# A change to a kernel

A Trainium2 kernel in raw Bass. Each change is traced through the code before it is run; then its result is given, and at the end why.

## The inputs

From the reference program:

~~~python
kernel_name = 'mk_seq_postln_d4_jaxref_r8_5e3ff8'
~~~

The reference program's inputs, by name, type and shape:

~~~text
L0_attn_hidden_states: float32 [1, 1024, 512]
L0_attn_up_w: float32 [128, 512]
L0_attn_gate_w: float32 [128, 512]
L0_attn_local_point: float32 [128]
L0_attn_local_approx_output: float32 [512, 128]
L0_attn_fuse_weight: float32 [512, 128, 6]
L0_attn_discount_factor: float32 [6]
L0_attn_ffn_gate_w: float32 [1248, 512]
L0_attn_ffn_up_w: float32 [1248, 512]
L0_attn_ffn_down_w: float32 [512, 1248]
L0_ffn_W_org: float32 [512, 512]
L0_ffn_lora_down: float32 [8, 512, 64]
L0_ffn_lora_up: float32 [8, 64, 512]
L0_ffn_lora_keys: float32 [8, 128]
L0_ffn_Wq: float32 [128, 512]
L1_attn_weight_qkv: float32 [6144, 512]
L1_attn_weight_proj: float32 [512, 4096]
L1_ffn_gate_w: int32 [512, 1792]
L1_ffn_gate_z: int32 [4, 1792]
L1_ffn_gate_s: float32 [4, 1792]
L1_ffn_up_w: int32 [512, 1792]
L1_ffn_up_z: int32 [4, 1792]
L1_ffn_up_s: float32 [4, 1792]
L1_ffn_down_w: int32 [1792, 512]
L1_ffn_down_z: int32 [14, 512]
L1_ffn_down_s: float32 [14, 512]
L2_attn_Win: float32 [64, 512]
L2_attn_bin: float32 [64]
L2_attn_ln1_w: float32 [4, 64]
L2_attn_ln1_b: float32 [4, 64]
L2_attn_phz_re: float32 [4, 64]
L2_attn_phz_im: float32 [4, 64]
L2_attn_lc_re: float32 [4, 64]
L2_attn_lc_im: float32 [4, 64]
L2_attn_sc_lin: float32 [4, 64]
L2_attn_ln2_w: float32 [4, 64]
L2_attn_ln2_b: float32 [4, 64]
L2_attn_W1: float32 [4, 256, 64]
L2_attn_b1: float32 [4, 256]
L2_attn_W2: float32 [4, 64, 256]
L2_attn_b2: float32 [4, 64]
L2_attn_lnl_w: float32 [64]
L2_attn_lnl_b: float32 [64]
L2_attn_Wout: float32 [512, 64]
L2_attn_bout: float32 [512]
L2_ffn_W_base: float32 [512, 512]
L2_ffn_b_base: float32 [512]
L2_ffn_A: float32 [64, 512]
L2_ffn_B: float32 [512, 64]
L2_ffn_WL: float32 [64, 512]
L2_ffn_WR: float32 [512, 64]
L3_attn_wq_w: float32 [512, 512]
L3_attn_wq_b: float32 [512]
L3_attn_wk_w: float32 [16, 512]
L3_attn_wk_b: float32 [16]
L3_attn_wv_w: float32 [16, 512]
L3_attn_wv_b: float32 [16]
L3_attn_wo_w: float32 [512, 512]
L3_attn_wo_b: float32 [512]
L3_ffn_w_gate: int32 [1376, 512]
L3_ffn_w_up: int32 [1376, 512]
L3_ffn_w_down: int32 [512, 1376]
L3_ffn_scale_gate: float32 []
L3_ffn_scale_up: float32 []
L3_ffn_scale_down: float32 []
~~~

## The kernel

This version passes the check below. Parts that the changes do not touch are left out, as marked.

~~~python
from contextlib import ExitStack
import numpy as np
import concourse.bass as bass
from concourse import mybir
F32 = mybir.dt.float32
F32R = mybir.dt.float32r
BF16 = mybir.dt.bfloat16
I32 = mybir.dt.int32
ALU = mybir.AluOpType
ACT = mybir.ActivationFunctionType
AX = mybir.AxisListType
P = 128
TOK = 1024
DIM = 512
NT = TOK // P
KC = DIM // P
HALF = 512
# ... lines 18 to 20 left out
class Chip:
    def __init__(self, nc, ctx):
        self.nc, self.ctx = nc, ctx
        self.x_tok = self.sb("x_tok", [P, NT, DIM], F32)
        self.x_feat = self.sb("x_feat", [P, KC, TOK], F32)
        self.ident = self.sb("ident", [P, P], F32)
# ... lines 27 to 37 left out
        self.bank = [psum[:, i, :] for i in range(8)]
    def sb(self, name, shape, dt, ctx=None):
        return (ctx or self.ctx).enter_context(self.nc.sbuf_tensor(name, shape, dt))
    def sem(self, name):
        return self.ctx.enter_context(self.nc.semaphore(name))
class Tail:
    NAMES = ("out_ready", "out_taken", "ln_step", "var_ready", "std_ready", "normed", "transposed", "feat_ready")
    def __init__(self, chip, out_bank, tr_bank, last=False, sems=None):
        self.c, self.out_bank, self.tr_bank, self.last = chip, out_bank, tr_bank, last
        (self.out_ready, self.out_taken, self.ln_step, self.var_ready, self.std_ready, self.normed,
         self.transposed, self.feat_ready) = chip.tail_sems if sems is None else sems
        if sems is None:
# ... lines 50 to 53 left out
    def dve(self, dve, t, bias=None):
        c, nc = self.c, self.c.nc
        row = c.x_tok[:, t, :]
        def step(ins):
# ... lines 58 to 61 left out
        if bias is None:
            nc.vector.tensor_tensor(row, row, self.out_bank[t % 2][:, :], ALU.add).then_inc(self.out_taken, 1)
            dve.wait_ge(self.out_taken, self.base + t + 1)
        else:
            nc.vector.tensor_tensor(row, row, self.out_bank[t % 2][:, :], ALU.add).then_inc(self.out_taken, 1)
            dve.wait_ge(self.out_taken, self.base + t + 1)
            step(nc.vector.tensor_tensor(row, row, bias[:, :], ALU.add))
        step(nc.vector.bn_stats(c.stats[:, t, :], row))
        nc.vector.bn_aggr(c.mean_var[:, t, :], c.stats[:, t, :]).then_inc(self.var_ready, 1)
        dve.wait_ge(self.std_ready, self.base + t + 1)
        step(nc.vector.reciprocal(c.rstd[:, t:t + 1], c.std[:, t:t + 1]))
        nc.vector.tensor_scalar(row, row, c.mean_var[:, t, 0:1], c.rstd[:, t:t + 1],
                                ALU.subtract, ALU.mult).then_inc(self.normed, 1)
# ... lines 75 to 79 left out
    def act_copy(self, act, t):
# ... lines 81 to 83 left out
        nc.scalar.copy(c.x_feat[:, :, t * P:(t + 1) * P], src).then_inc(self.feat_ready, 1)
# ... lines 85 to 92 left out
    def pe(self, pe, t):
# ... lines 94 to 99 left out
        for k in range(KC):
            ins = nc.tensor.transpose(self.tr_bank[t % 2][:, k * P:(k + 1) * P],
                                      c.x_tok[:, t, k * P:(k + 1) * P], c.ident[:, :])
# ... lines 103 to 112 left out
def setup(c):
# ... lines 114 to 116 left out
    with nc.Block() as block:
        @block.gpsimd
        def _(pool):
            nc.gpsimd.memset(c.eps[:, :], EPS)
            nc.gpsimd.memset(c.ident[:, :], 0.0).then_inc(zeroed, 1)
            pool.wait_ge(zeroed, 1)
            nc.gpsimd.affine_select(out=c.ident[:, :], in_=c.ident[:, :], compare_op=ALU.not_equal, fill=1.0,
# ... lines 124 to 126 left out
class FfnFront:
    UP = 2 * KC * P
    def __init__(self, c, name, weights, zeros=None, scales=None, scale=None, down_too=True):
        self.c, self.scope, self.name = c, ExitStack(), name
        self.weights, self.zeros, self.scales, self.scale = weights, zeros, scales, scale
# ... lines 132 to 136 left out
        if zeros is not None:
# ... lines 138 to 140 left out
        if scale is not None:
            self.sc = c.sb(f"{name}_sc", [P, 3], F32, self.scope)
            self.scale_loaded = c.sem(f"{name}_scale_loaded")
    def load_tile(self, sp, f, slot):
        sp.dma_start(self.raw[:, slot, :], self.weights[f]).then_inc(self.loaded[slot], 16)
# ... lines 146 to 148 left out
    def load_first(self, sp):
        self.load_tile(sp, 0, 0)
        if self.zeros is not None:
            self.load_zeros_scales(sp, 0)
        if self.scale is not None:
            for i, one in enumerate(self.scale):
                sp.dma_start(self.sc[:, i:i + 1], one.partition_broadcast(P)).then_inc(self.scale_loaded, 16)
        self.load_tile(sp, 1, 1)
def swiglu(c, front, down=None, last=None, x_loaded=None, first_loads=None, extra_loads=None,
           extra_dve=None, extra_pe=None, extra_act=None, extra_split=None, table=None):
    nc = c.nc
    name, tiles, quantised = front.name, front.tiles, front.down_too
    zeros, scale = front.zeros, front.scale
# ... lines 162 to 164 left out
    with ExitStack() as own:
        def sb(n, shape, dt, scope=own):
            return c.sb(f"{name}_{n}", shape, dt, scope)
        def sem(n):
            return c.sem(f"{name}_{n}")
# ... lines 170 to 175 left out
        if zeros is not None:
            z_int, s_all, zs_loaded = front.z_int, front.s_all, front.zs_loaded
        if scale is not None:
            sc, scale_loaded = front.sc, front.scale_loaded
        part_size = 4 * per * P
        front_size = (2 if zeros is None else 4) * width
        up_size = 2 * KC * TOK + 4 * up_width + HALF + front_size + 3
        if zeros is not None:
# ... lines 184 to 208 left out
        if extra_split is not None:
# ... lines 210 to 216 left out
        if zeros is None:
# ... lines 218 to 221 left out
        g_bank, u_bank = c.bank[0:2], c.bank[2:4]
        tail = Tail(c, c.bank[4:6], c.bank[6:8], last is not None)
# ... lines 224 to 229 left out
        if zeros is not None:
            centred, zs_used = sem("centred"), sem("zs_used")
        if last is not None:
            stored = sem("stored")
        def split_h(engine, t, g, part):
# ... lines 235 to 242 left out
            else:
                engine.wait_ge(h_hi, base["h_hi"] + u + 1)
                nc.vector.tensor_tensor(part_h[:, g, 1, 0:n, :], src, part_h[:, g, 0, 0:n, :].bitcast(F32),
                                        ALU.subtract).then_inc(h_lo, 1)
        def split_w_down(engine, f, part, slot=None):
            src = w_down[:, f if slot is None else slot, :]
            if part == 0:
                nc.scalar.copy(wd(0, f), src).then_inc(wd_hi, 1)
            else:
                engine.wait_ge(wd_hi, base["wd_hi"] + f + 1)
                nc.vector.tensor_tensor(wd(1, f), src, wd(0, f).bitcast(F32),
                                        ALU.subtract).then_inc(wd_lo, 1)
        with nc.Block() as block:
            if table is not None:
                @block.gpsimd
                def _(pool):
# ... lines 259 to 261 left out
            def _(sp):
                if first_loads is not None:
                    first_loads(sp)
                    front.load_first(sp)
                def load(f, slot, first):
                    if not first:
                        sp.wait_ge(w_lo, base["w_lo"] + f - 1)
                        front.load_tile(sp, f, slot)
                    if zeros is not None and not (first and slot == 0):
                        sp.wait_ge(zs_used, f)
                        front.load_zeros_scales(sp, f)
                    if first and slot == 1 and extra_loads is not None:
                        extra_loads(sp)
                    if first and slot == 1 and not quantised:
                        sp.dma_start(w_down[:, :, :], down).then_inc(down_loaded, 16)
                each_tile(sp, tiles, load)
                if last is not None:
# ... lines 279 to 283 left out
            def _(pe):
                if extra_pe is not None:
                    extra_pe[0](pe)
                def first_half():
                    for n, (w_part, x_part) in enumerate(PASSES):
# ... lines 289 to 294 left out
                        for which, bank, done in ((0, g_bank, gate_done), (1, u_bank, up_done)):
                            for k in range(KC):
                                at = (which * KC + k) * P
                                ins = nc.tensor.matmul(bank[0][:, :], w_up[:, 0, w_part, at:at + P],
# ... lines 299 to 302 left out
                def gate_and_up(f, slot, first):
                    if first and slot == 0:
                        first_half()
                    pe.wait_ge(w_lo, base["w_lo"] + f + 1)
                    for half in range(1 if first and slot == 0 else 0, 2):
                        if first and slot == 0:
# ... lines 309 to 311 left out
                        for which, bank, done in ((0, g_bank, gate_done), (1, u_bank, up_done)):
                            for k in range(KC):
                                at = (which * KC + k) * P
                                for n, (w_part, x_part) in enumerate(PASSES):
                                    ins = nc.tensor.matmul(bank[half][:, :], w_up[:, slot, w_part, at:at + P],
# ... lines 317 to 320 left out
                for t in range(NT):
                    if t >= 2:
                        pe.wait_ge(tail.out_taken, tail.base + t - 1)
                    if extra_pe is not None:
                        extra_pe[1](pe, t, tail.out_bank[t % 2], w_split)
                    for g in range(2):
                        pe.wait_ge(h_lo, base["h_lo"] + 2 * t + g + 1)
                        for f in groups[g]:
                            if t == 0:
                                pe.wait_ge(wd_lo, base["wd_lo"] + f + 1)
                            for n, (h_part, w_part) in enumerate(PASSES):
                                ins = nc.tensor.matmul(tail.out_bank[t % 2][:, :],
                                                       part_h[:, g, h_part, f - groups[g].start, :],
                                                       wd(w_part, f),
                                                       start=f == 0 and n == 0 and extra_pe is None,
# ... lines 336 to 341 left out
            def _(act):
                def split_x(half):
                    cols = slice(half * HALF, (half + 1) * HALF)
                    if x_loaded is not None:
                        act.wait_ge(x_loaded[half], 16)
                    nc.scalar.copy(x[:, 0, :, cols], c.x_feat[:, :, cols]).then_inc(x_hi, 1)
                def split_w_up(f, slot, first):
                    if quantised:
                        act.wait_ge(dequantised, base["dequantised"] + f + 1)
                    else:
                        act.wait_ge(loaded[slot], base["loaded"][slot] + 8 * (f - slot) + 16)
                    if not first:
                        act.wait_ge(up_done, base["up_done"] + 2 * f - 2)
                    nc.scalar.copy(w_up[:, slot, 0, :], stage[:, slot, 0:up_width]).then_inc(w_hi, 1)
# ... lines 356 to 361 left out
                def tile(f, slot, first):
                    silu(f, first and slot == 0)
                    if early == tiles:
                        split_w_down(act, f, 0, slot)
                    split_w_up(f + 2, slot, False)
# ... lines 367 to 370 left out
                if extra_act is not None:
# ... lines 372 to 402 left out
                if table is not None:
                    act.wait_ge(table.half_ready, 1)
                split_h(act, 1, 0, 0)
                for t in range(NT):
                    if extra_split is not None:
# ... lines 408 to 419 left out
            def _(dve):
                if scale is not None:
                    dve.wait_ge(scale_loaded, 16 * len(scale))
                def split_x(half):
                    dve.wait_ge(x_hi, base["x_hi"] + half + 1)
                    cols = slice(half * HALF, (half + 1) * HALF)
                    nc.vector.tensor_tensor(x[:, 1, :, cols], c.x_feat[:, :, cols], x[:, 0, :, cols].bitcast(F32),
                                            ALU.subtract).then_inc(x_lo, 1)
                def split_w_up(f, slot, first):
                    if zeros is not None:
                        dve.wait_ge(loaded[slot], base["loaded"][slot] + 8 * (f - slot) + 16)
                        dve.wait_ge(zs_loaded, 32 * f + 32)
                        nc.vector.tensor_tensor(stage[:, slot, :], w_int[:, slot, :], z_int[:, :],
                                                ALU.subtract).then_inc(centred, 1)
                        dve.wait_ge(centred, f + 1)
                        nc.vector.tensor_tensor(stage[:, slot, 0:up_width], stage[:, slot, 0:up_width],
                                                s_all[:, 0:up_width], ALU.mult).then_inc(dequantised, 1)
                        nc.vector.tensor_tensor(w_down[:, f, :], stage[:, slot, up_width:width],
                                                s_all[:, up_width:width], ALU.mult).then_inc(zs_used, 1)
                    elif quantised:
                        dve.wait_ge(loaded[slot], base["loaded"][slot] + 8 * (f - slot) + 16)
                        if not first:
                            dve.wait_ge(wd_lo, base["wd_lo"] + f - 1)
                        nc.vector.tensor_scalar(w_down[:, slot, :], w_int[:, slot, up_width:width], sc[:, 2:3], None,
                                                ALU.mult)
                        for i in range(2):
                            at = slice(i * KC * P, (i + 1) * KC * P)
                            ins = nc.vector.tensor_scalar(stage[:, slot, at], w_int[:, slot, at], sc[:, i:i + 1],
                                                          None, ALU.mult)
                        ins.then_inc(dequantised, 1)
                    if first and slot == 0:
                        split_x(0)
                    dve.wait_ge(w_hi, base["w_hi"] + f + 1)
                    nc.vector.tensor_tensor(w_up[:, slot, 1, :], stage[:, slot, 0:up_width],
                                            w_up[:, slot, 0, :].bitcast(F32), ALU.subtract).then_inc(w_lo, 1)
# ... lines 455 to 457 left out
                        dve.wait_ge(up_done, base["up_done"] + 2 * f + half + 1)
                        nc.vector.tensor_tensor(hidden[:, f, half * HALF:(half + 1) * HALF], gate[:, :],
                                                u_bank[half][:, :], ALU.mult).then_inc(product, 1)
                def tile(f, slot, first):
                    multiply(f)
# ... lines 463 to 473 stand in the diff
                    multiply(tiles - 1)
                    for g in range(2):
                        split_h(dve, 0, g, 1)
                        for f in groups[g]:
                            split_w_down(dve, f, 1)
# ... lines 479 to 488 left out
                for t in range(NT):
                    if extra_split is not None:
# ... lines 491 to 496 left out
    for counter, times in (("x_hi", 2), ("x_lo", 2), ("w_hi", tiles), ("w_lo", tiles), ("gate_done", 2 * tiles),
# ... lines 498 to 500 left out
        base[counter] += times
    for slot in range(2):
        base["loaded"][slot] += 16 * len(range(slot, tiles, 2))
class SeriesSplit:
    TERMS, FIRST = 7, 2
    SIZE = 2 * TERMS * P
    def __init__(self, c, terms, w_fuse, spare):
        self.c, self.terms, self.w_fuse, self.spare = c, terms, w_fuse, spare
# ... lines 509 to 516 left out
    def act(self, act, t, w_split):
# ... lines 518 to 521 left out
        elif self.FIRST <= t < NT:
            if t > self.FIRST:
                act.wait_ge(self.used, t - self.FIRST)
            nc.scalar.copy(self.part[:, 0, :, :], self.terms[:, :, t * P:(t + 1) * P]).then_inc(self.high, 1)
    def dve(self, dve, t, w_split):
        nc = self.c.nc
        if t == self.FIRST - 1:
            dve.wait_ge(self.w_high, 1)
            for m in range(self.TERMS):
                ins = nc.vector.tensor_tensor(self.low_weight(w_split, m), self.w_fuse[:, m, :],
                                              w_split[:, m, :].bitcast(F32), ALU.subtract)
            ins.then_inc(self.w_low, 1)
        elif self.FIRST <= t < NT:
            dve.wait_ge(self.high, t - self.FIRST + 1)
            nc.vector.tensor_tensor(self.part[:, 1, :, :], self.terms[:, :, t * P:(t + 1) * P],
                                    self.part[:, 0, :, :].bitcast(F32), ALU.subtract).then_inc(self.low, 1)
    def products(self, pe, t, bank, w_split):
        pe.wait_ge(self.w_low, 1)
        pe.wait_ge(self.low, t - self.FIRST + 1)
        for m in range(self.TERMS):
            for n, (t_part, w_part) in enumerate(PASSES):
                w = self.low_weight(w_split, m) if w_part else self.high_weights(w_split)[:, m, :]
                ins = self.c.nc.tensor.matmul(bank[:, :], self.part[:, t_part, m, :], w,
                                              start=m == 0 and n == 0, stop=False)
        ins.then_inc(self.used, 1)
def gradient_ffn(c, a):
    nc = c.nc
    G, GRAD_ORDER_MIN, THD = 6, 4, 2.5
    with ExitStack() as own:
# ... lines 551 to 554 left out
        terms = sb("terms", [P, G + 1, TOK])
        w_fuse = sb("w_fuse", [P, G + 1, DIM])
        with ExitStack() as until_terms:
            delta, keep = c.sb("series_delta", [P, TOK], F32, until_terms), c.sb("series_keep", [P, TOK], F32, until_terms)
        spare = c.sb("series_spare", [P, 4, DIM], F32R, own)
        point, disc = sb("point", [P, 1]), sb("disc", [P, G])
        diff, ratio = sb("diff", [P, G]), sb("ratio", [P, G])
# ... lines 562 to 564 left out
        step, tok_loaded = c.sem("series_step"), c.sem("x_tok_loaded")
        x_loaded = [c.sem(f"x_loaded{half}") for half in range(2)]
        def stream(sp):
            sp.dma_start(w_proj[:, :, :, :], a["L0_proj"]).then_inc(proj_loaded, 16)
            for half in range(2):
                cols = slice(half * HALF, (half + 1) * HALF)
                sp.dma_start(c.x_feat[:, :, cols], a["x_feat"].rearrange("(k p) n -> p k n", p=P)[:, :, cols])\
                    .then_inc(x_loaded[half], 16)
        def loads(sp):
            sp.dma_start(point[:, :], a["L0_point"]).then_inc(small_loaded, 16)
            sp.dma_start(disc[:, :], a["L0_disc"].partition_broadcast(P)).then_inc(small_loaded, 16)
# ... lines 576 to 581 stand in the diff
                for which in range(2):
                    for k in range(KC):
                        ins = nc.tensor.matmul(c.bank[4 + 2 * which + half][:, :], w_proj[:, which, k, :],
                                               c.x_feat[:, k, half * HALF:(half + 1) * HALF],
                                               start=k == 0, stop=k == KC - 1)
            ins.then_inc(projected, 1)
        def series(pe, t, bank, w_split):
            if t >= split.FIRST:
                split.products(pe, t, bank, w_split)
                return
            if t == 0:
                pe.wait_ge(fuse_loaded, 16)
                pe.wait_ge(step, G + 5)
            for m in range(G + 1):
                nc.tensor.matmul(bank[:, :], terms[:, m, t * P:(t + 1) * P], w_fuse[:, m, :],
                                 start=m == 0, stop=False)
# ... lines 598 to 610 stand in the diff
            dve.wait_ge(projected, 1)
# ... lines 612 to 632 stand in the diff
    if t + tail.base >= 2:
        pe.wait_ge(tail.out_taken, tail.base + t - 1)
    for k in range(chunks):
        ins = nc.tensor.matmul(tail.out_bank[t % 2][:, :], c.x_feat[:, k, t * P:(t + 1) * P], w[:, k, :],
                               start=k == 0, stop=k == chunks - 1)
    ins.then_inc(tail.out_ready, 1)
def lora_then_single_key(c, a, load_ahead):
    nc = c.nc
    E, R, K = 8, 64, P
    RC = E * R // P
    KV, PER, SLOTS = 8, 4, 3
    with ExitStack() as own:
        def sb(n, shape):
            return c.sb(f"lora_{n}", shape, F32, own)
        def sem(n):
            return c.sem(f"lora_{n}")
        w_org, w_eff = sb("w_org", [P, KC, DIM]), sb("w_eff", [P, KC, DIM])
        down, up, up_c = sb("down", [P, RC, DIM]), sb("up", [P, RC, DIM]), sb("up_c", [P, RC, DIM])
        wq, keys = sb("wq", [P, KC, K]), sb("keys", [P, E])
        mean, q, q_wide = sb("mean", [P, KC]), sb("q", [P, 1]), sb("q_wide", [P, P])
        top, neg, e, total, inv, coeff = (sb("top", [P, 1]), sb("neg", [P, 1]), sb("e", [P, E]),
                                          sb("total", [P, 1]), sb("inv", [P, 1]), sb("coeff", [P, E]))
        ones, wide_sum = sb("ones", [P, P]), sb("wide_sum", [P, 2, TOK])
        wv, wo = sb("wv", [P, KV, DIM]), sb("wo", [P, SLOTS, PER, DIM])
        pair, wo_sum, w_values = sb("pair", [P, 2, DIM]), sb("wo_sum", [P, KV, DIM]), sb("w_values", [P, KC, DIM])
        tail = Tail(c, c.bank[4:6], c.bank[6:8])
        tail_values = Tail(c, c.bank[4:6], c.bank[6:8])
        wv_loaded, wo_loaded = sem("wv_loaded"), [sem(f"wo_loaded{g}") for g in range(SLOTS)]
        paired, summed, merged, values_ready = sem("paired"), sem("summed"), sem("merged"), sem("values_ready")
        w_loaded, org_loaded, q_loaded = sem("w_loaded"), sem("org_loaded"), sem("q_loaded")
        ones_ready, mean_ready, q_ready, wide_ready = sem("ones"), sem("mean"), sem("q"), sem("wide")
        scores_ready, top_ready, e_ready, coeff_ready = sem("scores"), sem("top"), sem("e"), sem("coeff")
        delta_ready, eff_ready, step, mean_by_act = sem("delta"), sem("eff"), sem("step"), sem("mean_by_act")
        COEFF_STEP = 6
        with nc.Block() as block:
            @block.sync
            def _(sp):
                sp.dma_start(wq[:, :, :], a["L0_wq"]).then_inc(q_loaded, 16)
                sp.dma_start(keys[:, :], a["L0_keys"]).then_inc(q_loaded, 16)
                sp.dma_start(up[:, :, :], a["L0_up"]).then_inc(w_loaded, 16)
# ... lines 673 to 680 left out
                    if g == SLOTS:
                        sp.dma_start(wv[:, :, :], a["L1_wv"]).then_inc(wv_loaded, 16)
                load_ahead(sp)
            @block.gpsimd
            def _(pool):
# ... lines 686 to 691 stand in the diff
                    ins = nc.tensor.matmul(c.bank[0][:, 0:1], wq[:, k, :], mean[:, k:k + 1],
                                           start=k == 0, stop=k == KC - 1)
                ins.then_inc(q_ready, 1)
# ... lines 695 to 707 stand in the diff
                    if t:
                        tail.pe(pe, t - 1)
                pe.wait_ge(wv_loaded, 16)
                for g in range(KV):
                    pe.wait_ge(summed, g + 1)
                    for i in range(KC):
                        ins = nc.tensor.matmul(c.bank[i][:, :], wv[:, g, i * P:(i + 1) * P], wo_sum[:, g, :],
# ... lines 715 to 728 left out
            def _(act):
                for k in range(2, KC):
                    nc.scalar.activation(wide_sum[:, k - 2, :], c.x_feat[:, k, :], ACT.Copy,
                                         accum_out=mean[:, k:k + 1]).then_inc(mean_by_act, 1)
                act.wait_ge(top_ready, 1)
                nc.scalar.activation(e[:, :], c.bank[1][:, 0:E], ACT.Exp, bias=neg[:, 0:1], scale=K ** -0.5)\
                    .then_inc(e_ready, 1)
# ... lines 736 to 744 stand in the diff
            @block.vector
            def _(dve):
                count = 0
                def then(ins):
                    nonlocal count
                    count += 1
                    ins.then_inc(step, 1)
                    dve.wait_ge(step, count)
                then(nc.vector.tensor_reduce(mean[:, 0:2], c.x_feat[:, 0:2, :], AX.X, ALU.add))
# ... lines 754 to 756 left out
                then(nc.vector.tensor_copy(q[:, :], c.bank[0][:, 0:1]))
# ... lines 758 to 760 left out
                then(nc.vector.tensor_reduce(top[:, :], c.bank[1][:, 0:E], AX.X, ALU.max))
                nc.vector.tensor_scalar(neg[:, :], top[:, :], -(K ** -0.5), None, ALU.mult).then_inc(top_ready, 1)
                dve.wait_ge(e_ready, 1)
                then(nc.vector.tensor_reduce(total[:, :], e[:, :], AX.X, ALU.add))
                then(nc.vector.reciprocal(inv[:, :], total[:, :]))
                then(nc.vector.tensor_scalar(coeff[:, :], e[:, :], inv[:, 0:1], None, ALU.mult))
# ... lines 767 to 775 stand in the diff
                        dve.wait_ge(summed, g)
                    nc.vector.tensor_tensor(pair[:, :, :], wo[:, g % SLOTS, 0:2, :], wo[:, g % SLOTS, 2:4, :],
                                            ALU.add).then_inc(paired, 1)
                    dve.wait_ge(paired, g + 1)
                    nc.vector.tensor_tensor(wo_sum[:, g, :], pair[:, 0, :], pair[:, 1, :], ALU.add)\
                        .then_inc(summed, 1)
                add_heads(0)
                dve.wait_ge(org_loaded, 16)
                for i in range(KC):
                    dve.wait_ge(delta_ready, i + 1)
                    nc.vector.tensor_tensor(w_eff[:, i, :], w_org[:, i, :], c.bank[i][:, :], ALU.add)\
# ... lines 787 to 795 left out
                for i in range(KC):
                    dve.wait_ge(merged, i + 1)
                    nc.vector.tensor_copy(w_values[:, i, :], c.bank[i][:, :]).then_inc(values_ready, 1)
# ... lines 799 to 815 left out
C_DIM, C_DEPTH, C_FF = 64, 4, 256
class Rotation:
    LEVELS = 10
    def __init__(self, c):
# ... lines 820 to 824 left out
        self.other, self.tmp = (c.x_feat[:, 2 * i:2 * i + 2, :].rearrange("p a (b n) -> p (a b) n", b=2)
# ... lines 826 to 830 left out
        self.loaded, self.step = c.sem("rot_loaded"), c.sem("rot_step")
# ... lines 832 to 842 left out
    def dve(self, dve):
        nc, small, par = self.c.nc, self.small, self.par
        count = 0
        def then(ins):
            nonlocal count
            count += 1
            ins.then_inc(self.turn_step, 1)
            dve.wait_ge(self.turn_step, count)
# ... lines 851 to 878 left out
        for n in range(1, self.LEVELS):
# ... lines 880 to 882 left out
            then(tt(turn[:, n, 0, :], re, im, ALU.subtract))
            then(stt(turn[:, n, 1, :], cos, 2.0, sin, ALU.mult, ALU.mult))
        nc.vector.tensor_copy(re, re).then_inc(self.turns_ready, 1)
    def pool(self, pool, after_tile):
        nc, wave, other, tmp = self.c.nc, self.wave, self.other, self.tmp
        in_one_tile = {7: 3, 8: 2, 9: 1}
        count = 0
        def then(ins):
            nonlocal count
            count += 1
            ins.then_inc(self.step, 1)
            pool.wait_ge(self.step, count)
        mul = nc.gpsimd.tensor_tensor
        for half, (re, im, sign) in enumerate(((1.0, 0.0, 1.0), (0.0, 1.0, -1.0))):
# ... lines 897 to 902 left out
        for level in range(self.LEVELS):
            n, ops = 1 << level, 0
            def paced(ins):
                nonlocal ops, tile
# ... lines 907 to 915 left out
            paced(mul(wave[:, :, dst], wave[:, :, dst], tmp[:, :, src], ALU.subtract))
# ... lines 917 to 923 left out
        then(mul(tmp[:, :, 0], tmp[:, :, 0], tmp[:, :, 1], ALU.subtract))
        nc.gpsimd.tensor_scalar(self.start[:, :], tmp[:, :, 0], self.sign[:, 0:1], None, ALU.mult)\
            .then_inc(self.half_ready, 1)
def conv_stack(c, a, load_ahead, two):
# ... lines 928 to 931 left out
    with ExitStack() as own:
        def sb(n, shape):
            return c.sb(f"conv_{n}", shape, F32, own)
        def sem(n):
            return c.sem(f"conv_{n}")
# ... lines 937 to 940 left out
        cols = packed[:, at:at + 4 * C_DEPTH].rearrange("p (i n) -> p i n", i=C_DEPTH)
# ... lines 942 to 954 left out
        tail = Tail(c, c.bank[4:6], c.bank[6:8])
        tail_two = Tail(c, c.bank[0:2], c.bank[2:4], sems=[sem("two_" + n) for n in Tail.NAMES])
        tr_bank, half_bank, ff_bank = c.bank[0:2], (c.bank[2], c.bank[7]), c.bank[3:7]
# ... lines 958 to 960 left out
        step, h_in = sem("step"), sem("h_in")
# ... lines 962 to 966 left out
        with nc.Block() as block:
            @block.sync
            def _(sp):
# ... lines 970 to 977 left out
            def _(pool):
# ... lines 979 to 1019 left out
            def _(pe):
                def keep_busy(times):
                    for _ in range(times):
                        nc.tensor.matmul(ff_bank[0][:, 0:256], c.ident[:, :], rot.wave[:, 0, 0:256],
                                         start=True, stop=True)
                keep_busy(8)
                pe.wait_ge(in_loaded, 16)
                for t in range(NT):
                    for k in range(KC):
                        ins = nc.tensor.matmul(half_bank[t // HT][:, t % HT * LOW:(t % HT + 1) * LOW],
                                               c.x_feat[:, k, t * P:(t + 1) * P], w_in[:, k, :],
                                               start=k == 0, stop=k == KC - 1)
                ins.then_inc(h_in, 1)
                def transposes(n):
                    for half in range(2):
                        pe.wait_ge(normed, 2 * n + half + 1)
                        for t in range(NT // 2):
                            ins = nc.tensor.transpose(tr_bank[half][:, t * P:(t + 1) * P],
                                                      twice[:, half * NT // 2 + t, :, :]
                                                      .rearrange("p a d -> p (a d)"), c.ident[:, :])
                        ins.then_inc(turned_up, 1)
                def layer(i):
                    transposes(2 * i)
                    keep_busy(4)
# ... lines 1044 to 1050 left out
                    keep_busy(7)
# ... lines 1052 to 1072 left out
                    nc.tensor.matmul(ff_bank[3][:, :], c.ident[:, :], two.base[:, i, :], start=False, stop=True)\
                        .then_inc(two.made, 1)
                    keep_busy(5)
                keep_busy(8)
# ... lines 1077 to 1098 left out
            def _(act):
                act.wait_ge(packed_loaded, 16)
                def affine(n, weight, bias):
                    for half in range(2):
                        act.wait_ge(turned_up, 2 * n + half + 1)
                        nc.scalar.activation(normed2[0:LOW, half * HALF:(half + 1) * HALF], tr_bank[half][0:LOW, :],
                                             ACT.Identity, scale=weight, bias=bias).then_inc(n2_ready, 1)
                for i in range(C_DEPTH):
                    for half in range(2):
                        act.wait_ge(turned_up, 4 * i + half + 1)
                        nc.scalar.activation(y[:, half * HALF:(half + 1) * HALF], tr_bank[half][:, :], ACT.Silu,
                                             scale=cols[:, i, 0:1], bias=cols[:, i, 1:2])\
                            .then_inc(y_ready, 1)
                    affine(2 * i + 1, cols[0:LOW, i, 2:3], cols[0:LOW, i, 3:4])
# ... lines 1113 to 1132 left out
            def _(dve):
                state_of = {"count": 0, "base": 0}
                def then(ins):
                    state_of["count"] += 1
                    ins.then_inc(step, 1)
                    dve.wait_ge(step, state_of["base"] + state_of["count"])
# ... lines 1139 to 1145 left out
                def norm(n, copies, update=None):
                    for half in range(2):
                        at = tiles(half)
                        if update is not None:
# ... lines 1150 to 1152 left out
                        then(tt(centred[:, at, :], h[:, at, :], by_tile(mean, half), ALU.subtract))
# ... lines 1154 to 1170 left out
                PRE, STEPS = state_of["count"], 30
                for i in range(C_DEPTH):
                    state_of["count"], state_of["base"] = PRE, STEPS * i
# ... lines 1174 to 1192 left out
                    assert state_of["count"] == PRE + STEPS, state_of
                state_of["count"], state_of["base"] = PRE + STEPS * C_DEPTH, 0
# ... lines 1195 to 1203 left out
SPLIT = 3 * 2 * HD
SHIFTED = SPLIT + 4
def attention_plan():
# ... lines 1207 to 1215 left out
    plan, pending, step, value_lag = [], [], 0, 4
    n_max = n_score = 0
    def later(steps, *event):
        pending.append((step + steps, event))
    def flush(everything=False):
        while pending and (everything or min(pending)[0] <= step):
            at = pending.index(min(pending, key=lambda x: x[0]))
            _, event = pending.pop(at)
# ... lines 1224 to 1237 left out
    def next_max():
        nonlocal n_max
# ... lines 1240 to 1256 left out
    first = len(max_units(0))
    for n in range(first):
        next_max()
        while late and len(late) > 45 * (first - 1 - n) // first:
# ... lines 1261 to 1264 left out
    for i, qt in enumerate(order):
        for n in range(8 * (qt + 1)):
# ... lines 1267 to 1273 left out
            step += 1
            for _ in range(2 if i == 0 and n % 5 == 4 else 1):
# ... lines 1276 to 1282 left out
    step += 1000
# ... lines 1284 to 1300 left out
def causal_attention(c, weights, load_ahead):
# ... lines 1302 to 1308 left out
    with ExitStack() as own:
        def sb(n, shape, dt=F32, scope=own):
            return c.sb(f"mqa_{n}", shape, dt, scope)
        def sem(n):
            return c.sem(f"mqa_{n}")
# ... lines 1314 to 1329 left out
        max_bank, score_bank, value_bank = [c.bank[0], c.bank[1], c.bank[7]], [c.bank[2], c.bank[3], c.bank[5]], c.bank[4]
        turn_bank = c.bank[6]
# ... lines 1332 to 1338 left out
        SPREAD_BANKS, QUERY_BANKS = c.bank[2:4], c.bank[4:6]
# ... lines 1340 to 1345 left out
        max_ready, max_taken, step = sem("max_ready"), sem("max_taken"), sem("step")
# ... lines 1347 to 1353 left out
        def cols(t):
            return slice(t * P, (t + 1) * P)
        with nc.Block() as block:
            @block.sync
            def _(sp):
                load_ahead(sp)
                for event in plan:
                    if event[0] == "shift_rows":
                        i = event[1]
                        sp.wait_ge(turn_taken, turn_use[event] + 1)
                        sp.dma_start(stack[SPLIT:SHIFTED, :, cols(order[i])].bitcast(F32), rows[:, i % 2, :].bitcast(F32))\
                            .then_inc(rows_sent[i % 2], 16)
            @block.gpsimd
            def _(pool):
# ... lines 1368 to 1373 left out
                nc.gpsimd.affine_select(out=hide_k[:, :, :], in_=hide_k[:, :, :], compare_op=ALU.is_ge, fill=HIDE,
# ... lines 1375 to 1386 left out
                for event in plan:
                    kind, i = event[0], event[1]
                    qt = order[i] if kind not in EARLY else None
                    if kind == "score" and event[4] == qt:
# ... lines 1391 to 1393 left out
                        nc.gpsimd.affine_select(out=tile, in_=tile, compare_op=ALU.is_ge, fill=0.0, base=0,
# ... lines 1395 to 1403 left out
            def _(pe):
                pe.wait_ge(w_loaded, 64)
                for half in range(2):
                    for k in range(KC):
                        ins = nc.tensor.matmul(c.bank[6 + half], wk[:, k, :],
                                               c.x_feat[:, k, half * HALF:(half + 1) * HALF],
# ... lines 1410 to 1413 left out
                for event in plan:
# ... lines 1415 to 1418 left out
                    if kind == "query":
                        _, n, k = event
# ... lines 1421 to 1423 left out
                        ins = nc.tensor.matmul(QUERY_BANKS[n % 2], wq[:, k, cols(m)],
                                               c.x_feat[:, k, half * HALF:(half + 1) * HALF],
# ... lines 1426 to 1428 left out
                    elif kind == "turn_values":
                        for t in range(NT):
                            ins = nc.tensor.transpose(c.bank[6][:, t * 2 * HD:(t + 1) * 2 * HD],
                                                      k_full[SPLIT:P, cols(t)], c.ident[SPLIT:P, SPLIT:P])
# ... lines 1433 to 1443 left out
                    elif kind == "max":
                        _, _, n, heads, lo, width = event
# ... lines 1446 to 1471 left out
                    elif kind == "shift_rows":
                        pe.wait_ge(shift_ready, i + 1)
                        nc.tensor.transpose(turn_bank[0:4 * PAIRS, 0:P],
                                            shift[:, i % 2, :, :, :].rearrange("p h s j -> p (h s j)").bitcast(F32),
                                            c.ident[:, :]).then_inc(shift_turned, 1)
                    elif kind == "score":
                        _, _, n, u, kt = event
# ... lines 1479 to 1490 left out
                    elif kind == "value":
                        _, _, n, u, final, kt = event
# ... lines 1493 to 1526 left out
            def _(act):
# ... lines 1528 to 1534 left out
                for head in range(2):
                    nc.scalar.activation(keys[0:SPLIT, head, :], k_full[0:SPLIT, :], ACT.Identity,
                                         scale=head_rows[0:SPLIT, head:head + 1]).then_inc(k_hi, 1)
                for event in plan:
# ... lines 1539 to 1559 left out
                    elif kind == "value" and event[4] and event[3] % 4 == 3:
                        _, _, n, u, _, _ = event
# ... lines 1562 to 1582 left out
            def _(dve):
                count = 0
                def then(ins):
                    nonlocal count
                    count += 1
                    ins.then_inc(step, 1)
                    dve.wait_ge(step, count)
# ... lines 1590 to 1601 left out
                for head in range(2):
                    dve.wait_ge(k_hi, head + 1)
                    stt(keys[mid, head, :], k_full[mid, :], head_rows[mid, head:head + 1],
                        keys[mid, head, :].bitcast(F32), ALU.mult, ALU.subtract).then_inc(k_split, 1)
                for event in plan:
                    kind, i = event[0], event[1]
                    qt = order[i] if kind not in EARLY else None
                    if kind == "split":
                        n = event[1]
                        dve.wait_ge(q_rounded, n + 1)
                        stt(q_lo[:, n % 2, :], QUERY_BANKS[n % 2], bq[:, n % KC:n % KC + 1],
                            q_hi[:, n % 2, :].bitcast(F32), ALU.add, ALU.subtract).then_inc(q_split, 1)
# ... lines 1614 to 1629 left out
                    if kind == "max":
                        _, _, n, heads, lo, width = event
# ... lines 1632 to 1636 left out
                    elif kind == "shift":
# ... lines 1638 to 1649 left out
                        stt(low, found, -1.0, high.bitcast(F32), ALU.mult, ALU.subtract).then_inc(shift_ready, 1)
# ... lines 1651 to 1704 left out
def layout(v):
# ... lines 1706 to 1710 left out
    for n, k in (("z", "z"), ("s", "s")):
        g, u, d = (np.asarray(v[f"L1_ffn_{w}_{k}"]) for w in ("gate", "up", "down"))
        cols = lambda m: m.reshape(KC, 14, P).transpose(1, 0, 2).reshape(14, KC * P)
# ... lines 1714 to 1749 left out
    cols = np.stack([twice(g(n)) for n in ("ln1_w", "ln1_b", "ln2_w", "ln2_b")], 2)
# ... lines 1751 to 1770 left out
~~~

## The check

Each version is built for the chip and then run in the instruction-level simulator with its race detector on. The run must end, and the outputs must be finite and agree with the reference within bounds. A version can fail by a data race, a semaphore race, a deadlock, NaN or inf, wrong values, a read of memory that it has not written, or a refusal by the build. The simulator fills memory that was never written with NaN and refuses most reads of bytes that still belong to an earlier tile.

## Change 1, to the kernel above

~~~diff
--- before.py
+++ after.py
@@ -463,11 +463,13 @@
                     if early == tiles:
                         split_w_down(dve, f, 1, slot)
                     split_w_up(f + 2, slot, False)
+                    if first and extra_dve is not None:
+                        extra_dve[1 + slot](dve)
                 split_w_up(0, 0, True)
                 split_x(1)
                 split_w_up(1, 1, True)
                 if extra_dve is not None:
-                    extra_dve(dve)
+                    extra_dve[0](dve)
                 each_tile(dve, tiles - 2, tile)
                 multiply(tiles - 2)
                 if early == 0:
@@ -576,6 +578,8 @@
             sp.dma_start(w_fuse[:, :, :], a["L0_fuse"]).then_inc(fuse_loaded, 16)
             sp.dma_start(c.x_tok[:, :, :], a["x_tok"].rearrange("(t p) n -> p t n", p=P)).then_inc(tok_loaded, 16)
         def project(pe):
+            for _ in range(24):
+                nc.tensor.matmul(c.bank[0][:, 0:P], c.ident[:, :], c.ident[:, :], start=True, stop=True)
             pe.wait_ge(proj_loaded, 16)
             for half in range(2):
                 pe.wait_ge(x_loaded[half], 16)
@@ -598,13 +602,13 @@
         def ratios(act):
             act.wait_ge(diff_ready, 2)
             nc.scalar.activation(ratio[:, :], diff[:, :], ACT.Exp).then_inc(ratio_ready, 1)
-        def make_terms(dve):
-            count = 0
-            def then(ins):
-                nonlocal count
-                count += 1
-                ins.then_inc(step, 1)
-                dve.wait_ge(step, count)
+        count = 0
+        def then(dve, ins):
+            nonlocal count
+            count += 1
+            ins.then_inc(step, 1)
+            dve.wait_ge(step, count)
+        def first_term(dve):
             dve.wait_ge(small_loaded, 32)
             nc.vector.tensor_scalar(diff[:, 0:1], disc[:, 0:1], -1.0, None, ALU.mult).then_inc(diff_ready, 1)
             nc.vector.tensor_tensor(diff[:, 1:G], disc[:, 0:G - 1], disc[:, 1:G], ALU.subtract).then_inc(diff_ready, 1)
@@ -612,21 +616,26 @@
             for half in range(2):
                 cols = slice(half * HALF, (half + 1) * HALF)
                 nc.vector.tensor_copy(terms[:, 0, cols], c.bank[4 + half][:, :])
-                then(nc.vector.tensor_scalar(delta[:, cols], c.bank[6 + half][:, :], point[:, 0:1], None,
-                                             ALU.subtract))
-            then(nc.vector.tensor_scalar(keep[:, :], delta[:, :], THD, None, ALU.is_le))
-            then(nc.vector.scalar_tensor_tensor(keep[:, :], delta[:, :], -THD, keep[:, :], ALU.is_ge, ALU.mult))
+                then(dve, nc.vector.tensor_scalar(delta[:, cols], c.bank[6 + half][:, :], point[:, 0:1], None,
+                                                  ALU.subtract))
+        def next_terms(dve, orders):
+            for m in orders:
+                then(dve, nc.vector.scalar_tensor_tensor(terms[:, m, :], terms[:, m - 1, :], ratio[:, m - 1:m],
+                                                         delta[:, :], ALU.mult, ALU.mult))
+                if m == GRAD_ORDER_MIN + 1:
+                    then(dve, nc.vector.tensor_tensor(terms[:, m, :], terms[:, m, :], keep[:, :], ALU.mult))
+        def low_terms(dve):
             dve.wait_ge(ratio_ready, 1)
-            for m in range(1, G + 1):
-                then(nc.vector.scalar_tensor_tensor(terms[:, m, :], terms[:, m - 1, :], ratio[:, m - 1:m],
-                                                    delta[:, :], ALU.mult, ALU.mult))
-                if m == GRAD_ORDER_MIN + 1:
-                    then(nc.vector.tensor_tensor(terms[:, m, :], terms[:, m, :], keep[:, :], ALU.mult))
+            next_terms(dve, range(1, 4))
+        def high_terms(dve):
+            then(dve, nc.vector.tensor_scalar(keep[:, :], delta[:, :], THD, None, ALU.is_le))
+            then(dve, nc.vector.scalar_tensor_tensor(keep[:, :], delta[:, :], -THD, keep[:, :], ALU.is_ge, ALU.mult))
+            next_terms(dve, range(4, G + 1))
             dve.wait_ge(tok_loaded, 16)
         split = SeriesSplit(c, terms, w_fuse, spare)
         front = FfnFront(c, "L0_attn", a["L0_w"], down_too=False)
         swiglu(c, front, down=a["L0_down"], x_loaded=x_loaded, first_loads=stream,
-               extra_loads=loads, extra_dve=make_terms,
+               extra_loads=loads, extra_dve=(first_term, low_terms, high_terms),
                extra_pe=(project, series), extra_act=ratios, extra_split=split)
 def product_tiles(c, pe, tail, w, t, chunks=KC):
     nc = c.nc
@@ -686,6 +695,11 @@
                 nc.gpsimd.memset(ones[:, :], 1.0).then_inc(ones_ready, 1)
             @block.tensor
             def _(pe):
+                def keep_busy(times):
+                    for _ in range(times):
+                        nc.tensor.matmul(c.bank[7][:, 0:256], c.ident[:, :], c.x_feat[:, 0, 0:256],
+                                         start=True, stop=True)
+                keep_busy(4)
                 pe.wait_ge(q_loaded, 32)
                 pe.wait_ge(mean_ready, 1)
                 for k in range(KC):
@@ -695,13 +709,15 @@
                 pe.wait_ge(wide_ready, 1)
                 nc.tensor.matmul(c.bank[1][:, 0:E], q_wide[:, :], keys[:, :], start=True, stop=True)\
                     .then_inc(scores_ready, 1)
+                keep_busy(8)
                 pe.wait_ge(w_loaded, 32)
-                pe.wait_ge(coeff_ready, 2)
-                for i in range(KC):
-                    for r in range(RC):
+                for r in range(RC):
+                    pe.wait_ge(coeff_ready, 2 * r + 2)
+                    for i in range(KC):
                         ins = nc.tensor.matmul(c.bank[i][:, :], down[:, r, i * P:(i + 1) * P], up_c[:, r, :],
                                                start=r == 0, stop=r == RC - 1)
-                    ins.then_inc(delta_ready, 1)
+                        if r == RC - 1:
+                            ins.then_inc(delta_ready, 1)
                 pe.wait_ge(eff_ready, KC)
                 for t in range(NT):
                     product_tiles(c, pe, tail, w_eff, t)
@@ -736,9 +752,8 @@
                 act.wait_ge(w_loaded, 32)
                 act.wait_ge(step, COEFF_STEP)
                 for r in range(RC):
-                    ins = nc.scalar.activation(up_c[0:R, r, :], up[0:R, r, :], ACT.Copy,
-                                               scale=coeff[0:R, 2 * r:2 * r + 1])
-                ins.then_inc(coeff_ready, 1)
+                    nc.scalar.activation(up_c[0:R, r, :], up[0:R, r, :], ACT.Copy,
+                                         scale=coeff[0:R, 2 * r:2 * r + 1]).then_inc(coeff_ready, 1)
                 tail.act(act)
                 c.rot.act(act)
                 tail_values.act(act)
@@ -767,9 +782,8 @@
                 assert count == COEFF_STEP, count
                 dve.wait_ge(w_loaded, 32)
                 for r in range(RC):
-                    ins = nc.vector.tensor_scalar(up_c[R:P, r, :], up[R:P, r, :], coeff[R:P, 2 * r + 1:2 * r + 2],
-                                                  None, ALU.mult)
-                ins.then_inc(coeff_ready, 1)
+                    nc.vector.tensor_scalar(up_c[R:P, r, :], up[R:P, r, :], coeff[R:P, 2 * r + 1:2 * r + 2],
+                                            None, ALU.mult).then_inc(coeff_ready, 1)
                 def add_heads(g):
                     dve.wait_ge(wo_loaded[g % SLOTS], 16 * (g // SLOTS + 1))
                     if g:
~~~

### Trace

1. The hunks, in diff order.
 - swiglu DVE: `extra_dve[0](dve)` after the first two weight splits, and `extra_dve[1 + slot](dve)` inside `tile` when `first`.
 - `project`: 24 PE matmuls into `c.bank[0][:, 0:P]`, reading `c.ident`.
 - `make_terms` is cut into `first_term`, `low_terms` and `high_terms`, which share one `count` on semaphore `step`; buffers `terms`, `delta`, `keep`, `ratio`.
 - lora PE: `keep_busy(4)` and `keep_busy(8)` into `c.bank[7][:, 0:256]`, reading `c.ident` and `c.x_feat`.
 - lora PE delta loop: `r` becomes outer and `i` inner, with `coeff_ready` waits of `2 * r + 2`; banks 0 to 3.
 - lora ACT and DVE: every `up_c` instruction now increments `coeff_ready`.

2. `extra_dve` indices. Is any element of the three-tuple missed or out of range? `tile` runs with slot 0 and slot 1, so the indices are 1 and 2, gated by `first`. The body of `each_tile` is left out; its use in `load` shows the same `(f, slot, first)` signature, with one first trip per slot. On that reading each function runs once, in the order first, low, high. The other users of swiglu leave `extra_dve` at None, which the guard skips.

3. The `step` count. `series` waits for `G + 5` = 11. `first_term` gives 2 (one per half). `low_terms` gives orders 1, 2, 3, so 3 more, total 5. `high_terms` gives 2 for `keep`, then order 4 (1), order 5 (2, since `GRAD_ORDER_MIN + 1` = 5) and order 6 (1): total 11. The wait is met exactly. Order m reads `terms[:, m - 1, :]`, whose writer was followed by a `step` wait; `terms[:, 0, cols]` is followed on the same queue by two later instructions with waits, the last being half 1's delta. `keep` is written before order 5 reads it. These match.

4. Could `spare` overwrite `delta` or `keep` now that they live longer? Both come from `until_terms`, which closes before `spare` is made, and 4 x 512 fp32 is the same 8192 bytes as 2 x 1024 fp32, so they may share bytes. The printed uses of the split come in the `for t in range(NT)` loops, after all tiles. ACT reaches its loop after splitting hidden tiles whose `product` increments come from DVE `multiply` calls issued after `high_terms`, which itself ends with a wait. The first lines of `SeriesSplit.act` are left out; the printed position puts them after the terms.

5. Can DVE stall on `ratio_ready` in `low_terms`? `ratios` waits for `diff_ready` 2, which `first_term` supplies before tile 0. ACT's `extra_act` call is on left-out lines; it appears after ACT's `tile` definition. Nothing printed closes a cycle: `multiply(0)` and the split for tile 2 precede `low_terms`, so ACT's early work is served.

6. The `project` warm-up. Bank 0 is 2 KiB per partition and 128 fp32 use 512 bytes of it. The writers after it are PE's own gate matmuls into `g_bank` = banks 0 and 1, and the Trainium skill states that matmuls start and complete in program order. ACT reads the gate bank only on `gate_done`, which comes later. `ident` is made in the setup block. Both operands are F32 in SBUF and the output is PSUM, which is legal.

7. lora `keep_busy`. Bank 7 belongs to the tails' `tr_bank` = banks 6 and 7, first used in this block by `tail.pe`, after these matmuls on the same queue. `x_feat` is rewritten by `act_copy` only after a PE transpose, also later. The concurrent DVE and ACT accesses for the mean are reads. Nothing else in the early block touches bank 7. The access is ordered.

8. The delta accumulation. With RC = 512 / 128 = 4, banks 0 to 3 each hold one open group. `start=r == 0` falls at r = 0 for each bank, and the groups are in different banks, so one start does not clear another's bits. `delta_ready` is raised at r = 3 for i = 0, 1, 2, 3, giving 4 increments for the DVE waits of `i + 1`. The counts agree.

9. The `coeff_ready` counts. ACT writes `up_c[0:R, r, :]` (partitions 0 to 63) and increments once per r: 4. DVE writes `up_c[R:P, r, :]` (partitions 64 to 127) and increments once per r: 4. PE waits for 2, 4, 6, 8. The final total is 8, so no deadlock. Does a value of 2 mean that one increment came from each engine?

10. Trace of r = 0. After `step` reaches 6 and `w_loaded` is met, ACT and DVE each issue four independent instructions with no wait between them on the printed lines. DVE's r = 0 and r = 1 can complete before ACT's r = 0: `coeff_ready` is then 2 and PE passes `wait_ge(coeff_ready, 2)`. PE reads all 128 partitions of `up_c[:, 0, :]`, including partitions 0 to 63, which ACT has not finished. The mirror case, ACT twice first, leaves partitions 64 to 127 unwritten. The Trainium skill says in its architecture page that engines run in parallel and synchronise only through semaphores, so nothing keeps ACT and DVE in step.

11. Middle and last trips. At r = 1 the threshold 4 can be met by 3 + 1 or by 4 + 0; at r = 2 the threshold 6 by 4 + 2. Only r = 3, at 8, needs every increment. In the old code the single wait was for the full total of 2, one from each engine, and was unambiguous. Three of the four new waits can be met by different sets of increments. Timing makes it plausible as well: the two engines' costs per instruction differ, since the skill gives fp32 `tensor_scalar` a 2x mode on DVE while ACT runs one element per cycle with a pointer operand's extra cost.

12. Weighing. Steps 2 to 8 close on their counts or queue order, apart from the left-out lines named there. The fault of steps 10 and 11 is structural: one semaphore is incremented by two unordered engines and partial totals are waited on. Its consequence is an unordered read of `up_c`, possibly of unwritten bytes, but the ambiguous wait itself is what a detector meets first. The forecast is a semaphore race on `coeff_ready`, with a data race on `up_c` as the nearest alternative.

Verdict before the run: it fails with a semaphore race (chance of passing: 4 in 100).

### Result

The version failed with a semaphore race.

~~~text
SemaphoreRace: PE (I-1395) waits for semaphore $169 lora_coeff >= 2, which can be met by DVE (I-1739) (incremented it to 1), DVE (I-1740) (incremented it to 2) and also by Activation (I-1642) (incremented it to 5), Activation (I-1643) (incremented it to 6), Activation (I-1644) (incremented it to 7), Activation (I-1645) (incremented it to 8): on hardware the wait may pass after either.
~~~

## Trying a fix

Steps 9 to 11 found it: `lora_coeff` >= 2 is met by DVE alone (I-1739, I-1740) while the four listed Activation increments can raise it too, so 2 does not mean one from each engine. PE needs a separate count per writer. DVE's `step`, at `COEFF_STEP` beforehand, supplies one without a new semaphore.

~~~diff
--- before.py
+++ after.py
@@ -713,5 +713,6 @@
                 pe.wait_ge(w_loaded, 32)
                 for r in range(RC):
-                    pe.wait_ge(coeff_ready, 2 * r + 2)
+                    pe.wait_ge(coeff_ready, r + 1)
+                    pe.wait_ge(step, COEFF_STEP + r + 1)
                     for i in range(KC):
                         ins = nc.tensor.matmul(c.bank[i][:, :], down[:, r, i * P:(i + 1) * P], up_c[:, r, :],
@@ -783,6 +784,6 @@
                 dve.wait_ge(w_loaded, 32)
                 for r in range(RC):
-                    nc.vector.tensor_scalar(up_c[R:P, r, :], up[R:P, r, :], coeff[R:P, 2 * r + 1:2 * r + 2],
-                                            None, ALU.mult).then_inc(coeff_ready, 1)
+                    then(nc.vector.tensor_scalar(up_c[R:P, r, :], up[R:P, r, :], coeff[R:P, 2 * r + 1:2 * r + 2],
+                                                 None, ALU.mult))
                 def add_heads(g):
                     dve.wait_ge(wo_loaded[g % SLOTS], 16 * (g // SLOTS + 1))
~~~

PE now takes r + 1 increments from ACT on `coeff_ready` and 7, 8, 9, 10 from DVE on `step`, so each trip needs both halves of `up_c`. `then` keeps `count` in line and orders every later `step` increment after the earlier ones, so ACT's wait for 6 stays sound. The reads of bank 1 are still finished before the first delta matmul. The risks are a left-out absolute wait on `step` and a fault hidden by this one; both look unlikely. Chance of passing: 87 in 100.

The patched version passed the check.

The pass confirms that one in-order count per writer closes the race in the simulator; it was not run on a chip. The patch cures the fault and keeps the per-slice waits. `then` adds a DVE wait after each `up_c` write, slightly more order than PE needs. That the new increments upset no left-out absolute wait on `step` was a guess, which the pass bears out for the simulator only. The warm-up matmuls and the reordered series terms were not tested alone.

## Why change 1 failed

The rule that decides the case is the message's: a wait on a running total is ambiguous when increments of unordered engines can make up that total in different ways. A chip could be harmed too, by reading stale `up_c`; that run is not shown. Before the change, one increment per engine and a wait for the full 2 protected these lines.

The trace in hindsight. The verdict before the run was right. Steps 9 to 11 decided it: partial totals can be met by different mixes, and step 10's order of DVE twice first is one that the message prints. Step 3 is loose: in `first_term` half 1's copy into `terms[:, 0, cols]` has one later instruction with a wait there, not two; its conclusion stands.

Steps 2, 4 and 5 leaned on left-out lines (`each_tile`, the start of `SeriesSplit.act`, the place of `extra_act`). The patched version keeps those changed lines and passes the check, which settles these doubts for the simulator only.

To carry over. When a change replaces one wait for a full total by per-slice waits on a semaphore that two unordered engines increment, check whether each partial value can be reached by one engine alone or by an unintended mix.
